# A change to a kernel

A Trainium2 kernel in raw Bass. Each change is traced through the code before it is run; then its result is given, and at the end why.

## The inputs

From the reference program:

~~~python
kernel_name = 'mk_macaron_d1_jaxref_r8_63a2c7'
_drawn_inputs = setup_inputs
def setup_inputs(seed: int=0):
    np.random.seed(seed)
    _w = jnp.asarray
    def _L0_attn_setup():
        import jax, jax.numpy as jnp
        import numpy as np
        HEADS = 16
        DIM_HEAD = 64
        key = jax.random.key(seed)
        ks = jax.random.split(key, 5)
        b, n, dim = (4, 256, 128)
        return {'x': jax.random.normal(ks[0], (b, n, dim), dtype=jnp.float32), 'Wq': jax.random.normal(ks[1], (dim, HEADS * DIM_HEAD), dtype=jnp.float32) * dim ** (-0.5), 'Wkv': jax.random.normal(ks[2], (dim, DIM_HEAD), dtype=jnp.float32) * dim ** (-0.5), 'null_kv': jax.random.normal(ks[3], (DIM_HEAD,), dtype=jnp.float32), 'Wout': jax.random.normal(ks[4], (HEADS * DIM_HEAD, dim), dtype=jnp.float32) * (HEADS * DIM_HEAD) ** (-0.5)}
    _L0_attn_in = _L0_attn_setup()
    def _L0_ffn_setup():
        import jax, jax.numpy as jnp
        import numpy as np
        N_HEADS = 16
        NUM_EXPERTS = 4
        TOP_K = 2
        D_MODEL = 128
        GATE_HID = 128
        key = jax.random.key(seed)
        ks = jax.random.split(key, 12)
        B, T, C, E = (2, 128, D_MODEL, NUM_EXPERTS)
        s = 1.0 / np.sqrt(C)
        return {'hidden_states': jax.random.normal(ks[0], (B, T, C), jnp.float32), 'Wq': jax.random.normal(ks[1], (E, C, C), jnp.float32) * s, 'bq': jnp.zeros((E, C), jnp.float32), 'Wk': jax.random.normal(ks[2], (E, C, C), jnp.float32) * s, 'bk': jnp.zeros((E, C), jnp.float32), 'Wv': jax.random.normal(ks[3], (E, C, C), jnp.float32) * s, 'bv': jnp.zeros((E, C), jnp.float32), 'Wg1': jax.random.normal(ks[4], (C, GATE_HID), jnp.float32) * s, 'bg1': jnp.zeros((GATE_HID,), jnp.float32), 'Wg2': jax.random.normal(ks[5], (GATE_HID, E), jnp.float32) / np.sqrt(GATE_HID), 'bg2': jnp.zeros((E,), jnp.float32), 'Wo': jax.random.normal(ks[6], (C, C), jnp.float32) * s, 'bo': jnp.zeros((C,), jnp.float32)}
    _L0_ffn_in = _L0_ffn_setup()
    _d = {'L0_attn_x': _L0_attn_in['x'], 'L0_attn_Wq': _L0_attn_in['Wq'], 'L0_attn_Wkv': _L0_attn_in['Wkv'], 'L0_attn_null_kv': _L0_attn_in['null_kv'], 'L0_attn_Wout': _L0_attn_in['Wout'], 'L0_ffn_Wq': _L0_ffn_in['Wq'], 'L0_ffn_bq': _L0_ffn_in['bq'], 'L0_ffn_Wk': _L0_ffn_in['Wk'], 'L0_ffn_bk': _L0_ffn_in['bk'], 'L0_ffn_Wv': _L0_ffn_in['Wv'], 'L0_ffn_bv': _L0_ffn_in['bv'], 'L0_ffn_Wg1': _L0_ffn_in['Wg1'], 'L0_ffn_bg1': _L0_ffn_in['bg1'], 'L0_ffn_Wg2': _L0_ffn_in['Wg2'], 'L0_ffn_bg2': _L0_ffn_in['bg2'], 'L0_ffn_Wo': _L0_ffn_in['Wo'], 'L0_ffn_bo': _L0_ffn_in['bo']}
    _x0 = _d['L0_attn_x']
    _d['L0_attn_x'] = jax.random.normal(jax.random.fold_in(jax.random.key(seed), 1), (2, 1024, 128), dtype=_x0.dtype)
    del _x0
    return _d
def setup_inputs(seed=0):
    import zlib
    import numpy as np
    out = dict(_drawn_inputs(seed))
    spreads = {'L0_ffn_bq': (0.0, 0.8),
     'L0_ffn_bk': (0.0, 2.0),
     'L0_ffn_bv': (0.0, 0.1),
     'L0_ffn_bg1': (0.0, 2.0),
     'L0_ffn_bg2': (0.0, 0.8),
     'L0_ffn_bo': (0.0, 0.1)}
    factors = {'L0_ffn_Wg1': 8.0}
    for name, (base, spread) in spreads.items():
        noise = np.random.default_rng([zlib.crc32(name.encode()), seed]).standard_normal(out[name].shape)
        drawn = base * np.exp(spread * noise) if base else spread * noise
        out[name] = jnp.asarray(drawn.astype(out[name].dtype))
    for name, factor in factors.items():
        out[name] = (out[name] * factor).astype(out[name].dtype)
    return out
~~~

## The kernel

This version passes the check below. Parts that the changes do not touch are left out, as marked.

~~~python
from contextlib import ExitStack
import concourse.bass as bass
from concourse import mybir
F32 = mybir.dt.float32
BF16 = mybir.dt.bfloat16
ALU = mybir.AluOpType
ACT = mybir.ActivationFunctionType
AX = mybir.AxisListType.X
P = 128
C = 128
EPS = 1e-5
def build(nc, x_in, a_wq, a_wkv, a_null, a_wout, f_wq, f_bq, f_wk, f_bk, f_wv, f_bv,
          f_wg1, f_bg1, f_wg2, f_bg2, f_wo, f_bo, out):
    B, T, _ = x_in.shape
    NT = T // P
    HALF = 512
    E = f_wq.shape[0]
    FH = 16
    FD = C // FH
    F_SCALE = float(FD) ** -0.5
    UNITS = B * FH
    NB = 4
    SHIFT = 7
    AH, AD = 16, a_wkv.shape[1]
    PAIRS = AH // 2
    A_SCALE = float(AD) ** -0.5
    KEYS = T + 1
    RING = 8
    A_LAG = 4
    MASKED = -1e30
    with ExitStack() as ctx:
        def sb(name, shape, dt=F32):
            return ctx.enter_context(nc.sbuf_tensor(name, shape, dt))
        def sem(name):
            return ctx.enter_context(nc.semaphore(name))
        q_parts_dram = nc.dram_tensor("q_parts_dram", [UNITS, 3, FD, T], BF16)
        k_parts_dram = nc.dram_tensor("k_parts_dram", [UNITS, 3, FD, T], BF16)
        o_dram = nc.dram_tensor("o_dram", [UNITS, FD, 2, 4, HALF], F32)
# ... lines 39 to 80 left out
        ARENA = 159 * 256 + 128
# ... lines 82 to 102 left out
        Q_S_AT = at[0]
        q_s = carve([2, 2, 3, T], BF16)
        a_probs = carve([RING, KEYS + 3])
        PROBS_T_AT = at[0]
# ... lines 107 to 128 left out
        ps = ctx.enter_context(nc.psum_tensor("ps", [P, 8, HALF], F32))
        EXP_BANK = [0, 1, 2] * 5 + [1]
        MAX_BANK = [3, 5]
        PV_BANK = 7
        S_BANK = [3, 0]
        GATE_BANK = [6, 1]
        T_BANK = [5, 6]
# ... lines 136 to 151 left out
        pv_bank_free = sem("pv_bank_free")
# ... lines 153 to 207 left out
        o_loaded = [sem(f"o_loaded_{b}") for b in range(B)]
        den_ready = sem("den_ready")
        den_rec = sem("den_rec")
        on_ready = [sem(f"on_ready_{b}") for b in range(B)]
        y_done = sem("y_done")
        x_ready = sem("x_ready")
        out_stored = sem("out_stored")
        N_W = 14
        STEPS = [(qh, hh, 4 * qh + k) for qh in range(2) for hh in range(2) for k in range(4)]
        NS = len(STEPS)
        USES = [[(k, min(4, qt + 1 - k)) for k in range(0, qt + 1, 4)] for _, _, qt in STEPS]
        FIRST_USE = [sum(len(USES[s]) for s in range(t)) for t in range(NS)]
        Q_STEPS = (0, 3)
        V1_STEPS = range(A_LAG + 1, A_LAG + 5)
        P0_STEPS = (9, 10)
        Y_STEPS = (11, 12)
        V0_STEPS = range(9 + A_LAG, 11 + A_LAG)
        def q_turn(pg, first, h):
            return (2 if first else 4 * pg + 1) + h
        N_USES = sum(len(v) for v in USES)
        HB = FH // NB + 1
        TB = 2 * NT
        block = ctx.enter_context(nc.Block())
        @block.sync
        def _(sp):
            for b in range(B):
                sp.dma_start(x[:, b * NT:(b + 1) * NT, :], x_in[b].rearrange("(t p) c -> p t c", p=P)).then_inc(x_loaded[b], 16)
            for k, w in enumerate((f_wq, f_wk, f_wv)):
                sp.dma_start(w_experts[:, :, k, :], w.rearrange("e c d -> c e d")).then_inc(w_loaded, 16)
            sp.dma_start(w_experts[:, :, 3, :], f_bv.unsqueeze(0).broadcast_to([P, E, C])).then_inc(w_loaded, 16)
            with nc.allow_non_contiguous_dma(reason="biases onto partitions"):
# ... lines 239 to 251 left out
            def store_parts(f, b):
                for i, part_ready in enumerate((part1_ready, part2_ready, part3_ready)):
                    sp.wait_ge(part_ready, 4 * f + 4)
                    for k, dram in enumerate((q_parts_dram, k_parts_dram)):
                        sp.dma_start(dram.ap()[b * FH:(b + 1) * FH, i],
                                     parts[:, k, i, :]).then_inc(parts_stored, 16)
            def load_stacks(g, u, ul, first):
                if not first:
                    sp.wait_ge(scores_done, TB * u - TB * (NB - 1))
# ... lines 261 to 267 left out
            def store_o(g, u, ul):
                sp.wait_ge(o_ready, u + 1)
                for q in range(4):
                    sp.dma_start(o_dram.ap()[bass.ds(ul, 1), :, :, q, :].rearrange("u d k c -> (u d k) c"),
                                 o_unit[32 * q:32 * q + 2 * FD, g % 2, :]).then_inc(o_stored[g % 2], 16)
            def max_rows_in(g, u):
                sp.wait_ge(max_T_ready, u + 1)
                for part in range(2):
                    for blk in range(4):
                        sp.dma_start(
                            q_stack[96 + part:97 + part, g, :].rearrange("p (t b c) -> p t b c", t=NT, b=4)[:, :, blk, :],
                            max_T[32 * blk + NT * part:32 * blk + NT * part + NT, :]).then_inc(max_rows, 16)
            def ffn(ph):
                for b in range(B):
                    store_parts(ph * B + b, b)
                    sp.wait_ge(parts_stored, 96 * (B * ph + b + 1))
                    if b == 0:
                        sp.wait_ge(stacks_clear, 5 * ph + 4)
                        for g in range(NB):
                            load_stacks(g, ph * UNITS + g, g, ph == 0)
                max_rows_in(0, ph * UNITS)
                def load_o(b, u0, u1, stored):
                    for par in range(2):
                        sp.wait_ge(o_stored[par], 32 * UNITS * ph + 64 * ((stored + 1 - par) // 2))
                    sp.dma_start(o_all[(u0 - b * FH) * FD:(u1 - b * FH) * FD, b].rearrange("p k a t -> p (k a t)"),
                                 o_dram.ap()[u0:u1].rearrange("u d k q c -> (u d) (k q c)")).then_inc(o_loaded[b], 16)
                def body(ul, first, last):
                    for g in range(NB):
                        u = ph * UNITS + ul + g
                        if not (last and g == NB - 1):
                            max_rows_in((g + 1) % NB, u + 1)
                        if isinstance(ul, int) and ul == HB * NB and g == 0:
                            load_o(0, 0, FH, ul - 1)
                        if last and g == 1:
                            load_o(1, FH, UNITS - NB, ul)
                        if not (first and g == 0):
                            store_o((g - 1) % NB, u - 1, ul + g - 1)
                        if not last:
                            load_stacks(g, u + NB, ul + g + NB, False)
                body(0, True, False)
                with sp.Fori(1, HB) as i:
                    body(i * NB, False, False)
                for i in range(HB, UNITS // NB):
                    body(i * NB, False, i == UNITS // NB - 1)
                store_o(NB - 1, (ph + 1) * UNITS - 1, UNITS - 1)
                load_o(1, UNITS - NB, UNITS, UNITS)
            def load_wq(par, pg, pl):
                if not isinstance(pg, int) or pg >= 2:
                    sp.wait_ge(proj_done, 2 * pg - 2)
                sp.dma_start(wq_pair[:, par, :], a_wq[:, bass.ds(pl * 2 * AD, 2 * AD)]).then_inc(wq_loaded[par], 16)
# ... lines 318 to 326 left out
            def attention():
                for k in range(2):
                    load_wq(k, k, k)
                build_q_s(0, 0)
                def body(b, pl, last):
                    for k in range(2):
                        pg = b * PAIRS + pl + k
                        if not (last and k == 1):
                            build_q_s((k + 1) % 2, pg + 1)
                        if not last:
                            nxt = pl + k + 2
                            load_wq(k, pg + 2, nxt % PAIRS if isinstance(nxt, int) else nxt)
                for b in range(B):
                    body(b, 0, False)
                    with sp.Fori(1, PAIRS // 2 - 1) as i:
                        body(b, i * 2, False)
                    body(b, PAIRS - 2, b == B - 1)
# ... lines 344 to 351 left out
        def _(pool):
# ... lines 353 to 361 left out
            def wait(semaphore, value):
                pool.wait_ge(semaphore, value)
                pool.sem_inc(pool_waited, 1)
# ... lines 365 to 389 left out
            def clear_stacks(ph):
                if ph:
                    pool.wait_ge(a_scores, NS * PAIRS * B)
                nc.gpsimd.memset(q_stack[:, :, :], 0.0).then_inc(stacks_clear, 1)
                nc.gpsimd.memset(k_stack[:, :, :], 0.0).then_inc(stacks_clear, 1)
                nc.gpsimd.memset(v_unit[:, :, :, :], 0.0).then_inc(stacks_clear, 1)
                pool.wait_ge(stacks_clear, 5 * ph + 3)
                nc.gpsimd.memset(k_stack[96:98, :, :], 1.0).then_inc(stacks_clear, 1)
                pool.wait_ge(stacks_clear, 5 * ph + 4)
                nc.gpsimd.memset(v_unit[:, :, :, 1:2 * FD:2], 1.0).then_inc(stacks_clear, 1)
                pool.wait_ge(stacks_clear, 5 * ph + 5)
            def ffn(ph):
                clear_stacks(ph)
                if ph == 0:
                    pool.wait_ge(aw_loaded, 16 * 5)
                    for h in range(2):
                        nc.gpsimd.tensor_copy(null_sel[h * AD:(h + 1) * AD, h:h + (PAIRS - 1) * (AH + 2) + 1:AH + 2],
                                              null_col[h * AD:(h + 1) * AD, :].broadcast_to([AD, PAIRS])).then_inc(const_ready, 1)
                        pool.wait_ge(const_ready, 10 + h)
                for b in range(B):
                    split(ph * B + b)
                    if b == 0:
                        pool.wait_ge(part3_ready, 4 * (ph * B + 1))
                        pool.wait_ge(v_ready, 2 * (ph * B + 1))
                        for g in range(NB - 1):
                            prepare(g, ph * UNITS + g, g, ph == 0)
                pool.wait_ge(part3_ready, 4 * B * (ph + 1))
                pool.wait_ge(v_ready, 2 * B * (ph + 1))
                def sums():
                    pool.wait_ge(o_loaded[0], 16 * (ph + 1))
                    for g in range(2):
                        s = slice(g * HALF, (g + 1) * HALF)
                        for kind, total in ((1, den), (0, num)):
                            nc.gpsimd.tensor_tensor(total[:, 0, s], o_all[:, 0, kind, 0, s], o_all[:, 0, kind, 1, s],
                                                    ALU.add).then_inc(den_ready, 1)
                    pool.wait_ge(den_ready, 4 * (ph + 1))
                def body(ul, last):
                    for g in range(NB):
                        if not last or g == 0:
                            prepare((g - 1) % NB, ph * UNITS + ul + g - 1 + NB, ul + g - 1 + NB, False)
                        if isinstance(ul, int) and ul == HB * NB and g == 1:
                            sums()
                body(0, False)
                with pool.Fori(1, HB) as i:
                    body(i * NB, False)
                for i in range(HB, UNITS // NB):
                    body(i * NB, i == UNITS // NB - 1)
                for g in range(2):
                    s = slice(g * HALF, (g + 1) * HALF)
                    pool.wait_ge(den_rec, 2 * ph + g + 1)
                    nc.gpsimd.tensor_tensor(num[:, 0, s], num[:, 0, s], den[:, 0, s], ALU.mult).then_inc(on_ready[0], 1)
            def q_third(pg, h):
                s = slice(h * HALF, (h + 1) * HALF)
                wait(q2_ready, 2 * pg + h + 1)
                nc.gpsimd.tensor_tensor(q_part[:, 2, s], q_rest[:, s], q_part[:, 1, s], ALU.subtract).then_inc(q3_ready, 1)
                wait(q3_ready, 2 * pg + h + 1)
            def normalize(pg, t):
                n = 1 + (STEPS[t][2] + 1) * P
                wait(a_rsum_ready, NS * pg + t + 1)
                nc.gpsimd.tensor_scalar(a_probs[:, t % RING, 1:n], a_probs[:, t % RING, 1:n], a_rsum[:, t:t + 1], 1.0,
                                        ALU.mult, ALU.mult).then_inc(a_normed, 1)
                wait(a_normed, NS * pg + t + 1)
            def attention():
                for h in range(2):
                    q_third(0, h)
                def body(pg, last):
                    for k in range(2):
                        for t in range(NS):
                            normalize(pg + k, t)
                            if t - 1 in Q_STEPS and not (last and k == 1):
                                q_third(pg + k + 1, Q_STEPS.index(t - 1))
                with pool.Fori(0, B * PAIRS // 2 - 1) as i:
                    body(i * 2, False)
                body(B * PAIRS - 2, True)
            ffn(0)
            attention()
            ffn(1)
        @block.scalar
        def _(act):
            act.wait_ge(eps_ready, 1)
            act.sem_inc(probs_ready, TB)
            def norm_std(n, b):
                act.wait_ge(mv_ready, n + 1)
                nc.scalar.activation(rstd[:, b * NT:(b + 1) * NT], mean_var[:, b * NT:(b + 1) * NT, 1], ACT.Sqrt,
                                     bias=eps_col[:, 0:1]).then_inc(std_ready, 1)
            def norm_T(n, b, bank=0):
                for h in range(2):
                    act.wait_ge(xT_done, 2 * n + h + 1)
                    nc.scalar.activation(xnT[:, b, h * HALF:(h + 1) * HALF], ps[:, bank + h, :], ACT.Copy,
                                         accum_out=tok_sum[:, b, h:h + 1]).then_inc(xnT_ready, 1)
            def hidden(f):
                act.wait_ge(hid_done, f + 1)
                nc.scalar.activation(hid[:, :], ps[:, GATE_BANK[f % 2], 0:1].to_broadcast([P, P]), ACT.Relu, bias=bg1[:, 0:1],
                                     scale=1.0 / T).then_inc(hid_ready, 1)
            def gate_exp(f):
                act.wait_ge(gexp_in, f + 1)
                nc.scalar.activation(g_s[:, 1, :], g_s[:, 0, :], ACT.Exp).then_inc(gexp_out, 1)
# ... lines 487 to 497 left out
            def wait(semaphore, value):
                act.wait_ge(semaphore, value)
                act.sem_inc(act_waited, 1)
            def values_out(b):
                act.wait_ge(av_done, b + 1)
                nc.scalar.activation(av[:, b, :, :].rearrange("p t d -> p (t d)"), ps[:, 4, :], ACT.Copy).then_inc(av_ready, 1)
            def key_part(b, k):
# ... lines 505 to 510 left out
                else:
                    act.wait_ge(k3_ready, b + 1)
                    nc.scalar.activation(k_a[0:AD, b, 0:KEYS], kvf[0:AD, 0:KEYS], ACT.Copy).then_inc(keys_ready, 1)
            def q_first(pg, par, h):
                if h == 0 and (not isinstance(pg, int) or pg >= 1):
                    act.wait_ge(q_s_loaded[1 - par], 48 * (pg - 1 - (1 - par)) + 96)
                act.wait_ge(proj_done, 2 * pg + h + 1)
                nc.scalar.activation(q_part[:, 0, h * HALF:(h + 1) * HALF], ps[:, PV_BANK, :], ACT.Copy,
                                     scale=A_SCALE).then_inc(q1_ready, 1)
            def q_second(pg, h, k):
                act.wait_ge(pv_bank_free, k + 1)
                nc.scalar.activation(q_part[:, 1, h * HALF:(h + 1) * HALF], q_rest[:, h * HALF:(h + 1) * HALF],
                                     ACT.Copy).then_inc(q2_ready, 1)
            def a_exps(pg, t):
                qh, hh, qt = STEPS[t]
                n = 1 + (qt + 1) * P
                act.wait_ge(a_max, NS * pg + t + 1)
                if t >= RING or not isinstance(pg, int) or pg >= 1:
                    before, pair = (t - RING, pg) if t >= RING else (NS + t - RING, pg - 1)
                    use = FIRST_USE[before] + len(USES[before]) - 1
                    act.wait_ge(tr_done[use % 2], N_USES // 2 * pair + use // 2 + 1)
                nc.scalar.activation(a_probs[:, t % RING, 0:n],
                                     ps[:, S_BANK[t % 2]:S_BANK[t % 2] + (n + HALF - 1) // HALF, :].rearrange("p a b -> p (a b)")[:, 0:n],
                                     ACT.Exp, bias=a_neg_max[:, t:t + 1], accum_out=a_sum[:, t:t + 1]).then_inc(a_exp, 1)
            def a_evac(pg, t):
                qh, hh, qt = STEPS[t]
                for k, (kt, m) in enumerate(USES[t]):
                    use = FIRST_USE[t] + k
                    if use % 2 == 1:
                        act.wait_ge(tr_done[1], N_USES // 2 * pg + use // 2 + 1)
                        nc.scalar.activation(probs_T[qh][:, hh, kt:kt + m, (qt % 4) * P:(qt % 4 + 1) * P],
                                             ps[:, T_BANK[1], 0:m * P].rearrange("p (k q) -> p k q", q=P), ACT.Copy).then_inc(evac_act, 1)
            def p0_evac(b, h, bank):
                act.wait_ge(p0T_done, 2 * b + h + 1)
                if b and h == 0:
                    act.wait_ge(ay_done, 2 * b)
                nc.scalar.activation(p0_T[:, h * HALF:(h + 1) * HALF], ps[0:AH, bank, :], ACT.Copy).then_inc(p0T_ready, 1)
            def attention():
                norm_std(B, 0)
                norm_T(B, 0, 5)
                q_first(0, 0, 0)
                values_out(0)
                key_part(0, 0)
                q_second(0, 0, 0)
                q_first(0, 0, 1)
                key_part(0, 1)
                q_second(0, 1, 1)
                key_part(0, 2)
                for b in range(1, B):
                    norm_std(B + b, b)
                    norm_T(B + b, b, 5)
                    values_out(b)
                    for k in range(3):
                        key_part(b, k)
                act.wait_ge(null_done, 1)
                nc.scalar.activation(null_out[:, :], ps[0:AH, 5, 0:C], ACT.Copy).then_inc(null_ready, 1)
                def body(b, pl, switch, first, last):
                    for k in range(2):
                        pg = b * PAIRS + pl + k
                        turn = switch and k == 0
                        for t in range(NS):
                            if t >= A_LAG:
                                a_evac(pg, t - A_LAG)
                            elif not (first and k == 0):
                                a_evac(pg - 1, NS + t - A_LAG)
                            if turn and t - 1 in P0_STEPS:
                                p0_evac(b - 1, P0_STEPS.index(t - 1), PV_BANK)
                            if t - 1 in Q_STEPS and not (last and k == 1):
                                q_first(pg + 1, (k + 1) % 2, Q_STEPS.index(t - 1))
                            a_exps(pg, t)
                            if t - 1 in Q_STEPS and not (last and k == 1):
                                h = Q_STEPS.index(t - 1)
                                q_second(pg + 1, h, q_turn(pg, first and k == 0, h))
                for b in range(B):
                    body(b, 0, b > 0, b == 0, False)
                    with act.Fori(1, PAIRS // 2 - 1) as i:
                        body(b, i * 2, False, False, False)
                    body(b, PAIRS - 2, False, False, b == B - 1)
                for t in range(NS - A_LAG, NS):
                    a_evac(B * PAIRS - 1, t)
                norm_std(2 * B, 0)
                norm_T(2 * B, 0, 5)
                for h in range(2):
                    p0_evac(B - 1, h, 2 + h)
                hidden(B)
                gate_exp(B)
                split(B)
            def evacuate(g, u):
                act.wait_ge(pv_done, NT // 2 * u + NT // 2)
                act.wait_ge(o_stored[g % 2], 32 * (u - g % 2))
                nc.scalar.activation(o_unit[:, g % 2, :], ps[:, PV_BANK, :], ACT.Copy).then_inc(o_ready, 1)
            def exps(g, u, first):
                for t in range(TB):
                    act.wait_ge(scores_done, TB * u + t + 1)
# ... lines 605 to 609 left out
            def ffn(ph):
                if ph == 0:
                    norm_std(0, 0)
                    norm_std(1, 1)
                    norm_T(0, 0)
                    hidden(0)
                    gate_exp(0)
                else:
                    norm_std(2 * B + 1, 1)
                norm_T(2 * ph * B + 1, 1)
                hidden(ph * B + 1)
                if ph == 0:
                    split(0)
                gate_exp(ph * B + 1)
                split(ph * B + 1)
                def body(ul, first):
                    for g in range(NB):
                        exps(g, ph * UNITS + ul + g, first and g == 0)
                body(0, True)
                with act.Fori(1, UNITS // NB) as i:
                    body(i * NB, False)
                evacuate(NB - 1, ph * UNITS + UNITS - 1)
# ... lines 632 to 635 left out
        def _(dve):
            made = [0]
            def link(ins):
                made[0] += 1
                ins.then_inc(dve_link, 1)
                dve.wait_ge(dve_link, made[0])
            nc.vector.memset(eps_col[:, :], EPS).then_inc(eps_ready, 1)
            dve.sem_inc(max_read, 2)
            def norm(n, b):
                if n < B:
                    dve.wait_ge(x_loaded[b], 16)
                else:
                    dve.wait_ge(x_ready, 2 * (n - B) + 2)
                for t in range(b * NT, (b + 1) * NT):
                    ins = nc.vector.bn_stats(stats[:, t, :], x[:, t, :])
                link(ins)
                for t in range(b * NT, (b + 1) * NT):
                    ins = nc.vector.bn_aggr(mean_var[:, t, :], stats[:, t, :])
                ins.then_inc(mv_ready, 1)
                dve.wait_ge(std_ready, n + 1)
                if n:
                    dve.wait_ge(xT_done, 2 * n)
                link(nc.vector.reciprocal(rstd[:, b * NT:(b + 1) * NT], rstd[:, b * NT:(b + 1) * NT]))
                for t in range(b * NT, (b + 1) * NT):
                    ins = nc.vector.tensor_scalar(xn[:, t % NT, :], x[:, t, :], mean_var[:, t, 0:1], rstd[:, t:t + 1],
                                                  ALU.subtract, ALU.mult)
                    if t % 4 == 3:
                        ins.then_inc(xn_ready, 1)
# ... lines 664 to 730 left out
            def recip_0(ph, g):
                dve.wait_ge(den_ready, 4 * (ph + 1))
                s = slice(g * HALF, (g + 1) * HALF)
                nc.vector.reciprocal(den[:, 0, s], den[:, 0, s]).then_inc(den_rec, 1)
            def normalize_1(ph, g):
                dve.wait_ge(o_loaded[1], 32 * (ph + 1))
                s = slice(g * HALF, (g + 1) * HALF)
                link(nc.vector.tensor_tensor(den[:, 1, s], o_all[:, 1, 1, 0, s], o_all[:, 1, 1, 1, s], ALU.add))
                nc.vector.tensor_tensor(num[:, 1, s], o_all[:, 1, 0, 0, s], o_all[:, 1, 0, 1, s], ALU.add)
                link(nc.vector.reciprocal(den[:, 1, s], den[:, 1, s]))
                nc.vector.tensor_tensor(num[:, 1, s], num[:, 1, s], den[:, 1, s], ALU.mult).then_inc(on_ready[1], 1)
            def finish(f, b):
                for g in range(2):
# ... lines 744 to 746 left out
                    if 2 * n + g:
                        dve.wait_ge(x_ready, 2 * n + g)
                    nc.vector.tensor_tensor(ytmp[:, :, :], ps[:, g, :].rearrange("p (t c) -> p t c", c=C),
                                            bo[:, :].unsqueeze(1).broadcast_to([P, 4, C]), ALU.add).then_inc(dve_link, 1)
                    made[0] += 1
                    dve.wait_ge(dve_link, made[0])
                    nc.vector.scalar_tensor_tensor(xs, ytmp[:, :, :], 0.5, xs, ALU.mult, ALU.add).then_inc(x_ready, 1)
            def keys_in(b):
                if b:
                    dve.wait_ge(keys_ready, b)
                for h in range(2):
                    dve.wait_ge(kv_done, 2 * b + h + 1)
                    ins = nc.vector.tensor_copy(kvf[:, 1 + h * HALF:1 + (h + 1) * HALF], ps[:, 2 + h, :])
                nc.vector.tensor_copy(kvf[:, 0:1], null_col[:, :]).then_inc(kvf_ready, 1)
            def keys_rest(b):
                dve.wait_ge(k_split, 2 * b + 1)
                nc.vector.tensor_tensor(kvr[:, 0:KEYS], kvf[:, 0:KEYS], k_b[:, b, 0:KEYS], ALU.subtract).then_inc(kvr_ready, 1)
                dve.wait_ge(k_split, 2 * b + 2)
                nc.vector.tensor_tensor(k_b[0:AD, b, 0:KEYS], kvr[0:AD, 0:KEYS], k_a[0:AD, b, 0:KEYS], ALU.subtract).then_inc(k3_ready, 1)
            def q_rests(pg, h):
                if h == 0 and (not isinstance(pg, int) or pg >= 1):
                    dve.wait_ge(q3_ready, 2 * pg)
                dve.wait_ge(q1_ready, 2 * pg + h + 1)
                s = slice(h * HALF, (h + 1) * HALF)
                nc.vector.scalar_tensor_tensor(q_rest[:, s], ps[:, PV_BANK, :], A_SCALE, q_part[:, 0, s], ALU.mult,
                                               ALU.subtract).then_inc(pv_bank_free, 1)
            def a_maximum(pg, t):
                n = 1 + (STEPS[t][2] + 1) * P
                dve.wait_ge(a_scores, NS * pg + t + 1)
                nc.vector.tensor_reduce(a_neg_max[:, t:t + 1],
                                        ps[:, S_BANK[t % 2]:S_BANK[t % 2] + (n + HALF - 1) // HALF, :].rearrange("p a b -> p (a b)")[:, 0:n],
                                        AX, ALU.max, negate=True).then_inc(a_max, 1)
            def a_recip(pg, b, pl, t):
                qh, hh, qt = STEPS[t]
                dve.wait_ge(a_exp, NS * pg + t + 1)
                nc.vector.reciprocal(a_rsum[:, t:t + 1], a_sum[:, t:t + 1]).then_inc(a_rsum_ready, 1)
                dve.wait_ge(a_rsum_ready, NS * pg + t + 1)
                nc.vector.tensor_tensor(p0[:, b, qt, bass.ds(2 * pl + hh, 1)], a_probs[:, t % RING, 0:1], a_rsum[:, t:t + 1],
                                        ALU.mult).then_inc(p0_ready, 1)
            def a_evac(pg, t):
                qh, hh, qt = STEPS[t]
                for k, (kt, m) in enumerate(USES[t]):
                    use = FIRST_USE[t] + k
                    if use % 2 == 0:
                        dve.wait_ge(tr_done[0], N_USES // 2 * pg + use // 2 + 1)
                        nc.vector.tensor_copy(probs_T[qh][:, hh, kt:kt + m, (qt % 4) * P:(qt % 4 + 1) * P],
                                              ps[:, T_BANK[0], 0:m * P].rearrange("p (k q) -> p k q", q=P)).then_inc(evac_dve, 1)
            def o_evac(pg, pl, qh):
                dve.wait_ge(apv_done, 2 * pg + qh + 1)
                nc.vector.tensor_scalar(o_T[:, bass.ds(pl, 1), qh * HALF:(qh + 1) * HALF].rearrange("p a b -> p (a b)"),
                                        ps[:, PV_BANK, :], 1.0, None, ALU.mult).then_inc(pv_bank_free, 1)
            def add_out(b, g, bank):
                dve.wait_ge(ay_done, 2 * b + g + 1)
                xs = x[:, b * NT + 4 * g:b * NT + 4 * g + 4, :].rearrange("p t c -> p (t c)")
                nc.vector.tensor_tensor(xs, ps[:, bank, :], xs, ALU.add).then_inc(x_ready, 1)
            def attention():
                keys_rest(0)
                for b in range(1, B):
                    norm(B + b, b)
                    keys_in(b)
                    keys_rest(b)
                def body(b, pl, switch, first, last):
                    for k in range(2):
                        pg = b * PAIRS + pl + k
                        turn = switch and k == 0
                        before = (b - 1, PAIRS - 1) if turn else (b, pl + k - 1)
                        for t in range(NS):
                            a_maximum(pg, t)
                            if t >= A_LAG:
                                a_evac(pg, t - A_LAG)
                            elif not (first and k == 0):
                                a_evac(pg - 1, NS + t - A_LAG)
                            if t >= 2:
                                a_recip(pg, b, pl + k, t - 2)
                            elif not (first and k == 0):
                                a_recip(pg - 1, *before, NS + t - 2)
                            if t - 1 in Q_STEPS and not (last and k == 1):
                                q_rests(pg + 1, Q_STEPS.index(t - 1))
                            if t - 1 == V1_STEPS[-1] and not (first and k == 0):
                                o_evac(pg - 1, before[1], 1)
                            if turn and t - 1 in Y_STEPS:
                                add_out(b - 1, Y_STEPS.index(t - 1), PV_BANK)
                            if t - 1 == V0_STEPS[-1]:
                                o_evac(pg, pl + k, 0)
                for b in range(B):
                    body(b, 0, b > 0, b == 0, False)
                    with dve.Fori(1, PAIRS // 2 - 1) as i:
                        body(b, i * 2, False, False, False)
                    body(b, PAIRS - 2, False, False, b == B - 1)
                pg = B * PAIRS - 1
                for t in range(NS - 2, NS):
                    a_recip(pg, B - 1, PAIRS - 1, t)
                for t in range(NS - A_LAG, NS):
                    a_evac(pg, t)
                norm(2 * B, 0)
                o_evac(pg, PAIRS - 1, 1)
                gating(B, 0)
                add_out(B - 1, 0, 0)
                project(B, 0)
                add_out(B - 1, 1, 1)
            def ffn(ph):
                if ph == 0:
                    norm(0, 0)
                norm(2 * ph * B + 1, 1)
                if ph == 0:
                    gating(0, 0)
                    project(0, 0)
                gating(ph * B + 1, 1)
                project(ph * B + 1, 1)
                with dve.Fori(0, HB) as i:
                    for g in range(NB):
                        maxima(g, ph * UNITS + i * NB + g)
                for i in range(HB, UNITS // NB):
                    for g in range(NB):
                        maxima(g, ph * UNITS + i * NB + g)
                    if i < HB + 2:
                        recip_0(ph, i - HB)
                finish(ph * B, 0)
                if ph == 0:
                    norm(B, 0)
                normalize_1(ph, 0)
                if ph == 0:
                    q_rests(0, 0)
                    keys_in(0)
                normalize_1(ph, 1)
                if ph == 0:
                    q_rests(0, 1)
                finish(ph * B + 1, 1)
# ... lines 875 to 878 left out
        def _(pe):
            pe.wait_ge(const_ready, 5)
            pe.wait_ge(w_loaded, 16 * 12)
            def norm_T(n, b, bank=0):
                for h in range(2):
                    pe.wait_ge(xn_ready, 2 * n + h + 1)
                    for t in range(4):
                        ins = nc.tensor.transpose(ps[:, bank + h, t * P:(t + 1) * P], xn[:, 4 * h + t, :], ident[:, :])
                    ins.then_inc(xT_done, 1)
            def gates(n, f, b):
                pe.wait_ge(xnT_ready, 2 * n + 2)
                for h in range(2):
                    ins = nc.tensor.matmul(ps[:, GATE_BANK[b], 0:1], wg1[:, :], tok_sum[:, b, h:h + 1], start=h == 0, stop=h == 1)
                ins.then_inc(hid_done, 1)
                pe.wait_ge(hid_ready, f + 1)
                nc.tensor.matmul(ps[:, GATE_BANK[b], 8:8 + E], hid[:, :], wg2[:, :], start=True, stop=True).then_inc(logits_done, 1)
            def project(f, b):
                pe.wait_ge(mix_ready, f + 1)
# ... lines 897 to 899 left out
                for c in range(4):
                    nc.tensor.matmul(ps[:, 2 + c, :], w_mix[:, b, c // 2, :], xnT[:, b, (c % 2) * HALF:(c % 2 + 1) * HALF],
                                     start=True, stop=True).then_inc(qk_done, 1)
                for g in range(2):
                    for t in range(4):
# ... lines 905 to 938 left out
            LAG = 2
# ... lines 940 to 953 left out
            def finish(ph, b):
                for g in range(2):
                    pe.wait_ge(on_ready[b], 2 * ph + g + 1)
                    for t in range(4):
                        ins = nc.tensor.matmul(ps[:, g, t * C:(t + 1) * C], num[:, b, (4 * g + t) * P:(4 * g + t + 1) * P],
                                               wo[:, :], start=True, stop=True)
                    ins.then_inc(y_done, 1)
# ... lines 961 to 972 left out
            def queries(pg, k, b, par, h):
                if h == 0:
                    pe.wait_ge(wq_loaded[par], 8 * (pg - par) + 16)
                if not isinstance(pg, int) or k > 0:
                    pe.wait_ge(pv_bank_free, k)
                nc.tensor.matmul(ps[:, PV_BANK, :], wq_pair[:, par, :], xnT[:, b, h * HALF:(h + 1) * HALF],
                                 start=True, stop=True).then_inc(proj_done, 1)
# ... lines 980 to 997 left out
            def a_transposes(pg, t):
                qh, hh, qt = STEPS[t]
                pe.wait_ge(a_normed, NS * pg + t + 1)
                for k, (kt, m) in enumerate(USES[t]):
                    use = FIRST_USE[t] + k
                    if use >= 2 or not isinstance(pg, int) or pg >= 1:
                        pe.wait_ge(evac_act if use % 2 else evac_dve, N_USES // 2 * pg + use // 2)
                    for j in range(m):
                        ins = nc.tensor.transpose(ps[:, T_BANK[use % 2], j * P:(j + 1) * P],
                                                  a_probs[:, t % RING, 1 + (kt + j) * P:1 + (kt + j + 1) * P], ident[:, :])
                    ins.then_inc(tr_done[use % 2], 1)
            def a_values(pg, b, qh, k0, part):
                nk = 4 * (qh + 1)
                if part == 0:
                    last = [s for s in range(NS) if STEPS[s][0] == qh][-1]
                    done = (FIRST_USE[last] + len(USES[last])) // 2
                    pe.wait_ge(evac_dve, N_USES // 2 * pg + done)
                    pe.wait_ge(evac_act, N_USES // 2 * pg + done)
                    pe.wait_ge(pv_bank_free, k0)
                for kt in (2 * part, 2 * part + 1):
                    q0 = max(0, kt - 4 * qh) * P
                    for hh in range(2):
                        ins = nc.tensor.matmul(ps[hh * AD:(hh + 1) * AD, PV_BANK, q0:HALF], av[:, b, kt, :],
                                               probs_T[qh][:, hh, kt, q0:HALF], start=kt == 0, stop=kt == nk - 1)
                if kt == nk - 1:
                    ins.then_inc(apv_done, 1)
            def p0_transposes(b, h, bank):
                if h == 0:
                    pe.wait_ge(p0_ready, NS * PAIRS * (b + 1))
                for t in range(4):
                    ins = nc.tensor.transpose(ps[0:AH, bank, t * P:(t + 1) * P], p0[:, b, 4 * h + t, :], ident[:, :])
                ins.then_inc(p0T_done, 1)
            def outputs(b, g, bank):
                for t in range(4):
                    tok = slice((4 * g + t) * P, (4 * g + t + 1) * P)
                    for p in range(PAIRS):
                        nc.tensor.matmul(ps[:, bank, t * C:(t + 1) * C], o_T[:, p, tok], wout[:, p, :], start=p == 0, stop=False)
                    ins = nc.tensor.matmul(ps[:, bank, t * C:(t + 1) * C], p0_T[:, tok], null_out[:, :], start=False, stop=True)
                ins.then_inc(ay_done, 1)
            def attention():
# ... lines 1038 to 1041 left out
                pe.wait_ge(xnT_ready, 2 * 2 * B)
                for p in range(PAIRS):
                    ins = nc.tensor.matmul(ps[0:AH, 5, 0:C], null_sel[:, p * AH:(p + 1) * AH], wout[:, p, :],
                                           start=p == 0, stop=p == PAIRS - 1)
                ins.then_inc(null_done, 1)
                pe.wait_ge(keys_ready, B)
                pe.wait_ge(av_ready, B)
                pe.wait_ge(null_ready, 1)
                def body(b, pl, switch, first, last):
                    for k in range(2):
                        pg = b * PAIRS + pl + k
                        turn = switch and k == 0
                        bb = b - 1 if turn else b
                        bn = b + 1 if isinstance(pl, int) and pl + k == PAIRS - 1 else b
                        no_q = last and k == 1
                        for t in range(NS):
                            a_score_tile(pg, b, k, t)
                            if t >= A_LAG:
                                a_transposes(pg, t - A_LAG)
                            elif not (first and k == 0):
                                a_transposes(pg - 1, NS + t - A_LAG)
                            if t in Q_STEPS and not no_q:
                                h = Q_STEPS.index(t)
                                queries(pg + 1, q_turn(pg, first and k == 0, h), bn, (k + 1) % 2, h)
                            if t in V1_STEPS and not (first and k == 0):
                                a_values(pg - 1, bb, 1, 4 * pg + (1 if no_q else 3), V1_STEPS.index(t))
                            if turn and t in P0_STEPS:
                                h = P0_STEPS.index(t)
                                if h == 0:
                                    pe.wait_ge(pv_bank_free, 4 * pg + 4)
                                else:
                                    pe.wait_ge(p0T_ready, 2 * (b - 1) + 1)
                                p0_transposes(b - 1, h, PV_BANK)
                            if turn and t in Y_STEPS:
                                g = Y_STEPS.index(t)
                                if g == 0:
                                    pe.wait_ge(p0T_ready, 2 * b)
                                else:
                                    pe.wait_ge(x_ready, 2 * B + 2 * b - 1)
                                outputs(b - 1, g, PV_BANK)
                            if t in V0_STEPS:
                                if turn and t == V0_STEPS[0]:
                                    pe.wait_ge(x_ready, 2 * B + 2 * b)
                                a_values(pg, b, 0, 4 * pg + (2 if no_q else 4), V0_STEPS.index(t))
                for b in range(B):
                    body(b, 0, b > 0, b == 0, False)
                    with pe.Fori(1, PAIRS // 2 - 1) as i:
                        body(b, i * 2, False, False, False)
                    body(b, PAIRS - 2, False, False, b == B - 1)
                pg = B * PAIRS - 1
                for t in range(NS - A_LAG, NS):
                    a_transposes(pg, t)
                for part in range(4):
                    a_values(pg, B - 1, 1, 4 * pg + 3, part)
                norm_T(2 * B, 0, 5)
                pe.wait_ge(a_exp, NS * (pg + 1))
                for h in range(2):
                    p0_transposes(B - 1, h, 2 + h)
                gates(2 * B, B, 0)
                pe.wait_ge(p0T_ready, 2 * B)
                pe.wait_ge(pv_bank_free, 4 * (pg + 1))
                outputs(B - 1, 0, 0)
                project(B, 0)
                outputs(B - 1, 1, 1)
            def ffn(ph):
                if ph == 0:
                    norm_T(0, 0)
                    gates(0, 0, 0)
                norm_T(2 * ph * B + 1, 1)
                gates(2 * ph * B + 1, ph * B + 1, 1)
                if ph == 0:
                    project(0, 0)
                project(ph * B + 1, 1)
                pe.wait_ge(qkf_ready, 4 * B * (ph + 1))
                pe.wait_ge(v_ready, 2 * B * (ph + 1))
                u0 = ph * UNITS
                for t in range(NT):
                    max_tile(0, u0, t)
                for t in range(SHIFT):
                    max_tile(1, u0 + 1, t)
                for g in range(NB):
                    unit(g, u0 + g, g == 0, NB)
                with pe.Fori(1, UNITS // NB - 1) as i:
                    for g in range(NB):
                        unit(g, i * NB + (u0 + g), False, NB)
                for g in range(NB):
                    unit(g, u0 + UNITS - NB + g, False, NB - 1 - g)
                values(NB - 1, u0 + UNITS - 1, NT // 2 - 1)
                finish(ph, 0)
                if ph == 0:
                    norm_T(B, 0, 5)
                    pe.wait_ge(xnT_ready, 2 * B + 2)
                    queries(0, 0, 0, 0, 0)
                    keys(0)
                    queries(0, 1, 0, 0, 1)
                finish(ph, 1)
# ... lines 1138 to 1140 left out
_INS = ["L0_attn_x", "L0_attn_Wq", "L0_attn_Wkv", "L0_attn_null_kv", "L0_attn_Wout", "L0_ffn_Wq", "L0_ffn_bq", "L0_ffn_Wk",
        "L0_ffn_bk", "L0_ffn_Wv", "L0_ffn_bv", "L0_ffn_Wg1", "L0_ffn_bg1", "L0_ffn_Wg2", "L0_ffn_bg2", "L0_ffn_Wo", "L0_ffn_bo"]
def kernel(**inputs):
# ... lines 1144 to 1149 left out
    for name in _INS:
        a = _np.ascontiguousarray(inputs[name])
        arrays[f"in_{name}"] = a
        args.append(nc.dram_tensor(f"in_{name}", a.shape, _mybir.dt.from_np(a.dtype), kind="ExternalInput").ap())
    x_shape = inputs["L0_attn_x"].shape
    args.append(nc.dram_tensor("out_0", x_shape, _mybir.dt.float32, kind="ExternalOutput").ap())
# ... lines 1156 to 1159 left out
~~~

## The check

Each version is built for the chip and then run in the instruction-level simulator with its race detector on. The run must end, and the outputs must be finite and agree with the reference within bounds. A version can fail by a data race, a semaphore race, a deadlock, NaN or inf, wrong values, a read of memory that it has not written, or a refusal by the build. The simulator fills memory that was never written with NaN and refuses most reads of bytes that still belong to an earlier tile.

## Change 1, to the kernel above

~~~diff
--- before.py
+++ after.py
@@ -217,13 +217,14 @@
         NS = len(STEPS)
         USES = [[(k, min(4, qt + 1 - k)) for k in range(0, qt + 1, 4)] for _, _, qt in STEPS]
         FIRST_USE = [sum(len(USES[s]) for s in range(t)) for t in range(NS)]
-        Q_STEPS = (0, 3)
+        V0_STEPS = (0, 1)
         V1_STEPS = range(A_LAG + 1, A_LAG + 5)
         P0_STEPS = (9, 10)
         Y_STEPS = (11, 12)
-        V0_STEPS = range(9 + A_LAG, 11 + A_LAG)
-        def q_turn(pg, first, h):
-            return (2 if first else 4 * pg + 1) + h
+        def q_steps(turn):
+            return (3, 13 if turn else 10)
+        def q_uses(pg, first, h):
+            return 2 + h if first else 4 * pg + 1 + 2 * h
         N_USES = sum(len(v) for v in USES)
         HB = FH // NB + 1
         TB = 2 * NT
@@ -452,15 +453,18 @@
             def attention():
                 for h in range(2):
                     q_third(0, h)
-                def body(pg, last):
+                def body(pg, switch, last):
                     for k in range(2):
+                        q = q_steps(switch and k == 0)
                         for t in range(NS):
                             normalize(pg + k, t)
-                            if t - 1 in Q_STEPS and not (last and k == 1):
-                                q_third(pg + k + 1, Q_STEPS.index(t - 1))
-                with pool.Fori(0, B * PAIRS // 2 - 1) as i:
-                    body(i * 2, False)
-                body(B * PAIRS - 2, True)
+                            if t in q and not (last and k == 1):
+                                q_third(pg + k + 1, q.index(t))
+                for b in range(B):
+                    body(b * PAIRS, b > 0, False)
+                    with pool.Fori(1, PAIRS // 2 - 1) as i:
+                        body(i * 2 + b * PAIRS, False, False)
+                    body(b * PAIRS + PAIRS - 2, False, b == B - 1)
             ffn(0)
             attention()
             ffn(1)
@@ -568,6 +572,7 @@
                     for k in range(2):
                         pg = b * PAIRS + pl + k
                         turn = switch and k == 0
+                        q = q_steps(turn)
                         for t in range(NS):
                             if t >= A_LAG:
                                 a_evac(pg, t - A_LAG)
@@ -575,12 +580,12 @@
                                 a_evac(pg - 1, NS + t - A_LAG)
                             if turn and t - 1 in P0_STEPS:
                                 p0_evac(b - 1, P0_STEPS.index(t - 1), PV_BANK)
-                            if t - 1 in Q_STEPS and not (last and k == 1):
-                                q_first(pg + 1, (k + 1) % 2, Q_STEPS.index(t - 1))
+                            if t - 1 in q and not (last and k == 1):
+                                q_first(pg + 1, (k + 1) % 2, q.index(t - 1))
                             a_exps(pg, t)
-                            if t - 1 in Q_STEPS and not (last and k == 1):
-                                h = Q_STEPS.index(t - 1)
-                                q_second(pg + 1, h, q_turn(pg, first and k == 0, h))
+                            if t - 1 in q and not (last and k == 1):
+                                h = q.index(t - 1)
+                                q_second(pg + 1, h, q_uses(pg, first and k == 0, h))
                 for b in range(B):
                     body(b, 0, b > 0, b == 0, False)
                     with act.Fori(1, PAIRS // 2 - 1) as i:
@@ -809,6 +814,7 @@
                     for k in range(2):
                         pg = b * PAIRS + pl + k
                         turn = switch and k == 0
+                        q = q_steps(turn)
                         before = (b - 1, PAIRS - 1) if turn else (b, pl + k - 1)
                         for t in range(NS):
                             a_maximum(pg, t)
@@ -820,14 +826,14 @@
                                 a_recip(pg, b, pl + k, t - 2)
                             elif not (first and k == 0):
                                 a_recip(pg - 1, *before, NS + t - 2)
-                            if t - 1 in Q_STEPS and not (last and k == 1):
-                                q_rests(pg + 1, Q_STEPS.index(t - 1))
+                            if t - 1 == V0_STEPS[-1] and not (first and k == 0):
+                                o_evac(pg - 1, before[1], 0)
+                            if t - 1 in q and not (last and k == 1):
+                                q_rests(pg + 1, q.index(t - 1))
                             if t - 1 == V1_STEPS[-1] and not (first and k == 0):
                                 o_evac(pg - 1, before[1], 1)
                             if turn and t - 1 in Y_STEPS:
                                 add_out(b - 1, Y_STEPS.index(t - 1), PV_BANK)
-                            if t - 1 == V0_STEPS[-1]:
-                                o_evac(pg, pl + k, 0)
                 for b in range(B):
                     body(b, 0, b > 0, b == 0, False)
                     with dve.Fori(1, PAIRS // 2 - 1) as i:
@@ -836,6 +842,7 @@
                 pg = B * PAIRS - 1
                 for t in range(NS - 2, NS):
                     a_recip(pg, B - 1, PAIRS - 1, t)
+                o_evac(pg, PAIRS - 1, 0)
                 for t in range(NS - A_LAG, NS):
                     a_evac(pg, t)
                 norm(2 * B, 0)
@@ -1051,6 +1058,7 @@
                     for k in range(2):
                         pg = b * PAIRS + pl + k
                         turn = switch and k == 0
+                        q = q_steps(turn)
                         bb = b - 1 if turn else b
                         bn = b + 1 if isinstance(pl, int) and pl + k == PAIRS - 1 else b
                         no_q = last and k == 1
@@ -1060,15 +1068,19 @@
                                 a_transposes(pg, t - A_LAG)
                             elif not (first and k == 0):
                                 a_transposes(pg - 1, NS + t - A_LAG)
-                            if t in Q_STEPS and not no_q:
-                                h = Q_STEPS.index(t)
-                                queries(pg + 1, q_turn(pg, first and k == 0, h), bn, (k + 1) % 2, h)
+                            if t in V0_STEPS and not (first and k == 0):
+                                a_values(pg - 1, bb, 0, 4 * pg, V0_STEPS.index(t))
+                            if t in q and not no_q:
+                                h = q.index(t)
+                                if turn and h == 1:
+                                    pe.wait_ge(x_ready, 2 * B + 2 * b)
+                                queries(pg + 1, q_uses(pg, first and k == 0, h), bn, (k + 1) % 2, h)
                             if t in V1_STEPS and not (first and k == 0):
-                                a_values(pg - 1, bb, 1, 4 * pg + (1 if no_q else 3), V1_STEPS.index(t))
+                                a_values(pg - 1, bb, 1, 4 * pg + (1 if no_q else 2), V1_STEPS.index(t))
                             if turn and t in P0_STEPS:
                                 h = P0_STEPS.index(t)
                                 if h == 0:
-                                    pe.wait_ge(pv_bank_free, 4 * pg + 4)
+                                    pe.wait_ge(pv_bank_free, 4 * pg + 3)
                                 else:
                                     pe.wait_ge(p0T_ready, 2 * (b - 1) + 1)
                                 p0_transposes(b - 1, h, PV_BANK)
@@ -1079,16 +1091,14 @@
                                 else:
                                     pe.wait_ge(x_ready, 2 * B + 2 * b - 1)
                                 outputs(b - 1, g, PV_BANK)
-                            if t in V0_STEPS:
-                                if turn and t == V0_STEPS[0]:
-                                    pe.wait_ge(x_ready, 2 * B + 2 * b)
-                                a_values(pg, b, 0, 4 * pg + (2 if no_q else 4), V0_STEPS.index(t))
                 for b in range(B):
                     body(b, 0, b > 0, b == 0, False)
                     with pe.Fori(1, PAIRS // 2 - 1) as i:
                         body(b, i * 2, False, False, False)
                     body(b, PAIRS - 2, False, False, b == B - 1)
                 pg = B * PAIRS - 1
+                for part in range(2):
+                    a_values(pg, B - 1, 0, 4 * pg + 2, part)
                 for t in range(NS - A_LAG, NS):
                     a_transposes(pg, t)
                 for part in range(4):
~~~

### Trace

1. The diff, hunk by hunk.
 - Constants: `V0_STEPS` becomes (0, 1). `Q_STEPS` and `q_turn` give way to `q_steps(turn)` = (3, 10), or (3, 13) at a batch turn, and `q_uses`.
 - Pool `attention`: one loop over pairs becomes a per-batch head, loop and tail; `q_third` moves (`q2_ready`, `q3_ready`, `q_part`, `q_rest`).
 - ACT body: `q_first` and `q_second` move (`proj_done`, `q1_ready`, `pv_bank_free`).
 - DVE body: `o_evac(.., 0)` now runs one pair late, at t=2; `q_rests` moves; a tail `o_evac(pg, PAIRS - 1, 0)` is added.
 - PE body: V0 of the previous pair runs at t=0,1; queries move; the `pv_bank_free` thresholds change; the `x_ready` wait moves to queries h=1; a tail V0 is added.

2. Do the bank 7 counts still match? NS=16, PAIRS=8, B=2.
 - The two initial `q_rests` give `pv_bank_free`=2.
 - Pair 0 has only queries: h0 needs 2 and h1 needs 3, as `2 + h` says. Pair 0 ends at 4.
 - Pair pg≥1 starts at 4pg: V0 asks 4pg, queries h0 asks 4pg+1, V1 asks 4pg+2, queries h1 asks 4pg+1+2=4pg+3. It ends at 4pg+4.
 - DVE increments in that order: `o_evac(..,0)` at t=2, `q_rests` h0 at t=4, `o_evac(..,1)` at t=9, `q_rests` h1 at t=11 or 14.
 - In `q_second`, `k + 1` is 4pg+2 and 4pg+4, exactly the counts after the matching `q_rests`.

3. The last pair, pg=15, has no queries. V0(14) asks 60, V1(14) asks 61 (`1 if no_q`), and the count is then 62. Tail V0 asks 4·15+2=62, V1 asks 63, and `outputs(B - 1, 0, 0)` asks 64. DVE supplies 63 from the new tail `o_evac` and 64 from the one after `norm(2 * B, 0)`. These agree.

4. The batch turn is pair 8.
 - `p0_transposes` waits 4·8+3=35: 32 at entry, plus V0, q h0 and V1. The old 4pg+4 counted both queries, so the reduction is right.
 - h=1 of `p0_transposes` and both `outputs` keep their `p0T_ready` and `x_ready` waits.
 - Queries h1 at t=13 follow `pe.wait_ge(x_ready, 2 * B + 2 * b)`, which is 6 and is reached only after both `add_out` calls. Bank 7 is therefore read before it is overwritten.
 - `outputs` at t=11 and 12 need `o_T` of pair 7 in both halves; the wait for 35 covers both evacuations.

5. Can the turn deadlock? At t=13 PE first issues score tile 13 and the transposes of step 9, then waits on `x_ready`. DVE at t=13 needs score 13, the transposes of step 9 and `a_exp` of step 11, and then runs the second `add_out`. None of these lies behind the wait. ACT reaches `q_first` h1 at t=14 and frees DVE's `q_rests`, which also sits at t=14 after `a_maximum(14)`. `a_exps(14)` needs the tr_done of step 6, which PE did at t=10. No cycle.

6. Can Pool block the others? At t=3 Pool waits for `q2_ready` from ACT's t=4, after `a_exps(4)`. DVE's `q_rests` at t=4 follows `a_evac(pg, 0)`, which needs `a_normed` of step 0, already done. At t=10 Pool waits on ACT's t=11; DVE there needs the transposes of step 7, whose normalize is done. At t=13 Pool waits on ACT's t=14, needing normalize 10. Pool reaches normalize(13) through `a_recip(13)` at DVE's t=15; PE's t=15 needs only normalize 11. All of these proceed.

7. Does the Pool loop cover every pair? For b=0: body(0) gives 0,1; i=1,2 gives 2..5; body(6) gives 6,7. For b=1 it gives 8..15, with `switch` only at pair 8. ACT, DVE and PE use the same turn. `pool_waited` gains the same total, in a changed order; its readers, if any, are in lines left out.

8. Buffers with longer lives.
 - `probs_T[0]` of pg-1 is now read at t=0,1 of pg. It is next written by `a_evac(pg, 0)`, which waits on tr_done from PE's t=4. The Trainium skill's TensorE page says matmuls complete in program order, so the reads are finished. The evac counts 12(pg-1)+4 are long met.
 - `q_rest`: `dve.wait_ge(q3_ready, 2 * pg)` at h=0 covers both halves of the pair before.
 - `q_part`: ACT's h=0 wait on `q_s_loaded` precedes every new write, and Pool follows through `q2_ready`.
 - `o_T` slot 0 of batch 1 is now written in pair 9, after apv_done, which PE issues later than batch 0's outputs.

9. Groups in bank 7: V0's two parts at t=0,1 have only score tiles and transposes between them, in other banks (score tiles are left out, but `S_BANK` starts at 3 and 0). The queries at 3 and 10 do not split V1 at 5..8. `bb` picks the old batch's `av` at the turn. Every new operand repeats an existing form.

10. Did the old position of V0 order something else? For the last pair the old V0, at t=13,14, preceded score tile 15, so `a_scores` at 256 implied that `probs_T[0]` had been read. Now V0(15) follows that tile. Pool's `clear_stacks(1)` waits `pool.wait_ge(a_scores, NS * PAIRS * B)` and then clears `q_stack`, `k_stack` and `v_unit`. Pool's final `normalize` does not order it behind the tail V0 either. If a stack shares bytes with `probs_T[0]`, this is a race. The `carve` lines that decide are left out. The wait on scores fits stacks laid over `q_s`, and V1(15) reading `probs_T[1]` after the same wait was accepted. The printed lines show no overlap.

11. Other tail writers: DVE `norm(2 * B, 0)` follows the new `o_evac(pg, PAIRS - 1, 0)`, which waits apv_done 31, so its writes come after the tail V0. ACT and SP work in the second FFN hangs on that norm through `mv_ready` and later semaphores. DVE's tail `a_recip` needs only `a_exp` 15, so nothing loops there.

12. Weighing. Counts, turn, tail and lifetimes close on printed lines. The riskiest new access is the tail V0 reading `probs_T[0]` beside Pool's clears; only the unprinted layout could break it. V0's regular read closes on tr_done from the later transposes. The forecast is a pass, with a data race over the tail layout as the main alternative.

Verdict before the run: it passes the check (chance of passing: 77 in 100).

### Result

The version passed the check.

## Why change 1 passed

A near version deadlocked:

~~~text
DeadlockException: Deadlock detected!
simulate(): machine quiescent with 18 timeline(s) still parked — deadlock:
  core 0 I-13197: parked on SemWait { wait: SyncWait { sync_type: semaphore, id: 119, ant_name: Some("q_s_loaded_1"), wait_mode: sem_ge_imm, wait_value: Some(480), wait_reg: None }, receive_overhead_ns: 12 }
  core 0 I-2493: parked on SemWait { wait: SyncWait { sync_type: semaphore, id: 123, ant_name: Some("a_rsum_ready"), wait_mode: sem_ge_imm, wait_value: Some(143), wait_reg: None }, receive_overhead_ns: 8 }
[cut]
~~~

From that version to this one:

~~~diff
--- before.py
+++ after.py
@@ -459,6 +459,6 @@
                         for t in range(NS):
                             normalize(pg + k, t)
-                            if t - 1 in q and not (last and k == 1):
-                                q_third(pg + k + 1, q.index(t - 1))
+                            if t in q and not (last and k == 1):
+                                q_third(pg + k + 1, q.index(t))
                 for b in range(B):
                     body(b * PAIRS, b > 0, False)
~~~

The tightest place is Pool at the batch turn, pair 8, where the second query half sits at step 13. `q_third(pg + k + 1, q.index(t))` under `if t in q` runs after `normalize(8, 13)`. That waits for `a_rsum_ready` 128+13+1=142, which DVE supplies at its t=15 of pair 8 through `a_recip(pg, b, pl + k, t - 2)`.

The near version tested `t - 1 in q`, so `normalize(8, 14)` came first. It waits for 16·8+14+1=143, the printed value. DVE issues that reciprocal only at t=0 of pair 9, through `a_recip(pg - 1, *before, NS + t - 2)`, behind `a_maximum(9, 0)`. That needs `a_scores` 145 and so the queries of pair 9. The second half of their third part is the `q_third(9, 1)` stuck behind `normalize(8, 14)`.

The other printed wait fits: `q_s_loaded_1` 480 equals 48·(9-1)+96, the load for pair 9. The waiter is likely PE's score tile; `a_score_tile` and `build_q_s` are left out and the message names no engine.

The deciding rule comes from the code: each engine issues in order, and steps 14 and 15 of a pair get their reciprocal only in the next pair (for the last pair, in DVE's tail). Earlier, `Q_STEPS = (0, 3)` put `q_third` no later than t=4, far from that boundary.

On a chip. No chip run of this version is shown, and a pass in the simulator leaves that open.

The trace in hindsight. The forecast was right. Step 6 decided it: "Pool reaches normalize(13) through `a_recip(13)` at DVE's t=15", still inside pair 8 and ahead of pair 9's first maximum. It did not remark that one step later the cycle closes. Step 10 rested on the left-out `carve` lines: whether `q_stack`, `k_stack` or `v_unit` share bytes with `probs_T[0]`. The pass settles that doubt for the simulated run, since the race detector reported nothing. Step 7 left open the readers of `pool_waited`, and step 9 took the score banks partly from `S_BANK`; the pass shows no fault from either.

To carry over. When work that feeds the next loop trip is moved late in a software-pipelined body, check that every wait ahead of it on the same queue is met within the current trip. Here the reciprocals of the last two steps are issued only in the next trip, behind work that needs the moved result.
